# A change to a kernel

A Trainium2 kernel in raw Bass. Each change is traced through the code before it is run; then its result is given, and at the end why.

## The inputs

The reference program's inputs, by name, type and shape:

~~~text
L0_attn_x: float32 [8, 512, 128]
L0_attn_W1q: float32 [128, 128]
L0_attn_b1q: float32 [128]
L0_attn_W2q: float32 [128, 128]
L0_attn_b2q: float32 [128]
L0_attn_W1k: float32 [128, 128]
L0_attn_b1k: float32 [128]
L0_attn_W2k: float32 [128, 128]
L0_attn_b2k: float32 [128]
L0_attn_W1v: float32 [128, 128]
L0_attn_b1v: float32 [128]
L0_attn_W2v: float32 [128, 128]
L0_attn_b2v: float32 [128]
L0_attn_ln_w: float32 [128]
L0_attn_ln_b: float32 [128]
L0_ffn_w_gate: float32 [352, 128]
L0_ffn_w_up: float32 [352, 128]
L0_ffn_w_down: float32 [128, 352]
L1_attn_Wq: float32 [128, 1024]
L1_attn_bq: float32 [1024]
L1_attn_Wk: float32 [128, 64]
L1_attn_bk: float32 [64]
L1_attn_Wv: float32 [128, 64]
L1_attn_bv: float32 [64]
L1_attn_Wo: float32 [1024, 128]
L1_attn_bo: float32 [128]
L1_ffn_Wg: float32 [128, 8]
L1_ffn_bg: float32 [8]
L1_ffn_W1: float32 [8, 128, 512]
L1_ffn_b1: float32 [8, 512]
L1_ffn_W2: float32 [8, 512, 128]
L1_ffn_b2: float32 [8, 128]
~~~

## The kernel

This version passes the check below. Parts that the changes do not touch are left out, as marked.

~~~python
from contextlib import ExitStack
import numpy as np
import concourse.bass as bass
from concourse import mybir
F32 = mybir.dt.float32
F32R = mybir.dt.float32r
U32 = mybir.dt.uint32
ALU = mybir.AluOpType
ACT = mybir.ActivationFunctionType
X = mybir.AxisListType.X
P = 128
EPS = 1e-5
BLOCK = 16
FP4_MAX = 6.0
class Ring:
    def __init__(self, banks, order, base=None):
# ... lines 17 to 22 left out
    def at(self, name):
        bank, before = self.place[name]
        return bank, self.base(bank) + before
class Links:
    def __init__(self, engine, semaphore, base):
        self.engine, self.semaphore, self.base, self.count = engine, semaphore, base, 0
    def __call__(self, instruction, between=lambda: None):
        instruction.then_inc(self.semaphore, 1)
        self.count += 1
        value = self.base + self.count
        value = value if isinstance(value, int) else self.engine.snap(self.engine.to_reg(value))
        between()
        self.engine.wait_ge(self.semaphore, value)
def two_layers(nc, a, out):
    NB, S, D = a["L0_attn_x"].shape
    TT = S // P
    I0 = a["L0_ffn_w_gate"].shape[0]
    DK = a["L1_attn_Wk"].shape[1]
    H = a["L1_attn_Wq"].shape[1] // DK
    E = a["L1_ffn_Wg"].shape[1]
    HID = a["L1_ffn_W1"].shape[2]
    HC = HID // P
    IC = -(-I0 // P)
    IW = [min(P, I0 - P * c) for c in range(IC)]
    NBI, NBD = I0 // BLOCK, D // BLOCK
    SCALE0 = 1.0 / float(np.sqrt(np.float32(D * 256)))
    SCALE1 = 1.0 / float(np.sqrt(DK))
    assert (D, DK, TT, HC) == (P, 64, 4, 4) and H % 4 == 0
    ATT = H * TT
    STEPS = ATT + E * HC
    LAG = 3
    WIDE = 2
    PARTS = 4
    HEADS = 4
    LEAD = 3
    RAW = 6
# ... lines 59 to 72 stand in the diff
        return ("o", *divmod(k, TT)) if k < ATT else ("ye", *divmod(k - ATT, HC))
    def step_of(kind, n, c):
# ... lines 75 to 84 stand in the diff
        if LEAD < ahead <= H and c == 0:
            uses.append(("mx", ahead - 1, TT - 1))
        if ahead < H:
# ... lines 88 to 100 stand in the diff
            7: [("s0", j) for j in range(TT)], 9: ["o0"], 13: ["xqt"], 15: [("g0", i) for i in range(TT)],
            17: [("u0", 0)], 19: [("u0", 1), ("ht", 0)], 21: [("dn", 0), ("u0", 2), ("ht", 1)],
            23: [("dn", 1), ("u0", 3), ("ht", 2)], 25: [("dn", 2), ("ht", 3)], 27: [("dn", 3)],
        }.get(s, [])
    def pe_order(first, last):
        order = []
        for k in range(STEPS):
            order += small_uses(k)
            if k == TURN_AT and not first:
                order.append("yt")
# ... lines 111 to 121 stand in the diff
                                    for which in ((True, False), (False, False), (False, True)))
    wide_order = []
    for k in range(STEPS + LAG):
        if k >= LAG and job(k - LAG)[2] == 0:
            wide_order.append(job(k - LAG)[:2])
    OUTB = 2
    per_row_out = Ring(OUTB, wide_order).total
    scratch_g = nc.dram_tensor("gates_scratch", [E, S], F32, kind="Internal").ap()
    scratch_s = nc.dram_tensor("sums_scratch", [GROUP, S], F32, kind="Internal").ap()
    scratch_r = nc.dram_tensor("inverse_scratch", [GROUP, S], F32, kind="Internal").ap()
    ctx = ExitStack()
    with ctx:
        def sb(name, shape, dt=F32):
            return ctx.enter_context(nc.sbuf_tensor(name, shape, dt))
        def sem(name):
            return ctx.enter_context(nc.semaphore(name))
        w1_h, w1_l = sb("w1_h", [P, E, HID], F32R), sb("w1_l", [P, E, HID], F32R)
        w2_h, w2_l = sb("w2_h", [P, E * HC, P], F32R), sb("w2_l", [P, E * HC, P], F32R)
        wq_h, wq_l = sb("wq_h", [P, H, 2, DK], F32R), sb("wq_l", [P, H, 2, DK], F32R)
        wk_h, wk_l = sb("wk_h", [P, 2, DK], F32R), sb("wk_l", [P, 2, DK], F32R)
        wv_h, wv_l = sb("wv_h", [P, DK], F32R), sb("wv_l", [P, DK], F32R)
        wg_h, wg_l = sb("wg_h", [P, E], F32R), sb("wg_l", [P, E], F32R)
        wo = sb("wo", [P, H // 2, P])
        w0 = sb("w0", [P, 6, P])
        wg0, wu0 = sb("wg0", [P, I0]), sb("wu0", [P, I0])
        wd0 = sb("wd0", [P, IC, P])
        b0 = sb("b0", [P, 5])
        b2v_row, lnw_row, lnb_row = sb("b2v_row", [P, P]), sb("lnw_row", [P, P]), sb("lnb_row", [P, P])
        bq, bk = sb("bq", [P, H]), sb("bk", [P, 1])
        bv_row, bg_row = sb("bv_row", [P, DK]), sb("bg_row", [P, E])
        bo = sb("bo", [P, 1])
        b1, b2 = sb("b1", [P, E * HC]), sb("b2", [E, P])
        ident, causal = sb("ident", [P, P]), sb("causal", [P, P])
        earlier = sb("earlier", [P, E, E])
        ARENA = 7
        at = nc.sbuf_base + (-nc.sbuf_base) % 64
# ... lines 158 to 162 left out
        hid0, s0t, sg = over("hid0", [P, 3, S], 1), over("s0t", [P, TT, S], 1), over("sg", [P, TT, I0], 1)
# ... lines 164 to 172 left out
        x_h, x_l = sb("x_h", [P, S], F32R), sb("x_l", [P, S], F32R)
        next_h, next_l = over("next_h", [P, S], 0, F32R), over("next_l", [P, S], 6, F32R)
        k_hl, k_h1 = sb("k_hl", [P, S], F32R), sb("k_h1", [P, S], F32R)
        vf = t1[:, 0:TT * DK].rearrange("p (i d) -> p i d", i=TT)
        v_h, v_l = sb("v_h", [P, TT, P], F32R), sb("v_l", [P, TT, P], F32R)
        wide = sb("wide", [P, WIDE, S])
# ... lines 179 to 186 left out
        gp = sb("gp", [P, TT, E])
        gsel = sb("gsel", [P, TT, E])
        gcmp, geq = (t[:, 0:TT * E * E].rearrange("p (j o) -> p j o", o=E) for t in (t1, t2))
        gs = sb("gs", [P, 4, TT])
        gate_t = sb("gate_t", [E, S])
        prod = sb("prod", [P, S])
# ... lines 193 to 199 stand in the diff
        small_free = [sem(f"small_free{i}") for i in range(SMALL)]
        first_full, wide_full = sem("first_full"), sem("wide_full")
        lo_done, second_done = sem("lo_done"), sem("second_done")
        out_free = [sem(f"out_free{i}") for i in range(OUTB)]
        v_done = sem("v_done")
        k_rounded, xh_done, x_copied = sem("k_rounded"), sem("xh_done"), sem("x_copied")
        qh_done = sem("qh_done")
        m_loaded = [sem(f"m_loaded{i}") for i in range(2)]
        sums_stored, sums_loaded = sem("sums_stored"), sem("sums_loaded")
        inverted, inverse_stored = sem("inverted"), sem("inverse_stored")
        inv_loaded = [sem(f"inv_loaded{i}") for i in range(2)]
        normed = sem("normed")
        logits_ready, gate_exp = sem("logits_ready"), sem("gate_exp")
        gates_done, gates_stored = sem("gates_done"), sem("gates_stored")
        gate_loaded = [sem(f"gate_loaded{i}") for i in range(2)]
        y_ready, stored = sem("y_ready"), sem("stored")
        x1_done, x1_kept = sem("x1_done"), sem("x1_kept")
        x0_done, xq_done = sem("x0_done"), sem("xq_done")
# ... lines 218 to 224 stand in the diff
            pieces.append(("wq", n))
        for e in range(E):
            pieces += [("w1", e), ("w2", e)]
        w1_dram, w2_dram = a["L1_ffn_W1"], a["L1_ffn_W2"]
        def piece_source(kind, n):
            if kind == "wq":
                return a["L1_attn_Wq"][:, n * 512:(n + 1) * 512]
            if kind == "w1":
                return w1_dram[n]
            return w2_dram[n].rearrange("(c p) f -> p c f", p=P)
        def copies(w):
            return [w[..., d, :] for d in range(2)]
        def piece_parts(kind, n):
            if kind == "wq":
                return [copies(t[:, 8 * n:8 * n + 8]) for t in (wq_h, wq_l)]
            if kind == "w1":
                return [w1_h[:, n, :]], [w1_l[:, n, :]]
            return [[t[:, HC * n:HC * n + HC, :].rearrange("p c f -> p (c f)")] for t in (w2_h, w2_l)]
        def piece_staged(kind, n):
            src = staged(n)
            return src.rearrange("p (h d) -> p h d", d=DK) if kind == "wq" else src
# ... lines 246 to 253 stand in the diff
            i, before = ring.at(name)
            eng.wait_ge(free[i], before + 1)
        ring_end = Ring(SMALL, ["yt"], lambda i: ring_before.total[i] + first_row[i] + (NB - 2) * per_row[i]
                        + last_row[i])
        block = ctx.enter_context(nc.Block())
# ... lines 259 to 263 left out
        def rings(b, first, last):
            base = lambda i: ring_before.total[i] + (0 if first else b * per_row[i] + first_row[i] - per_row[i])
            return Ring(SMALL, pe_order(first, last), base), out_ring(b)
        def steps_before(b, first, k):
            return b * STEPS + (max(k, 0) if first else k)
        def out_ring(b):
# ... lines 270 to 302 stand in the diff
                dst = staged(n)
                if kind == "w2":
                    dst = dst.rearrange("p (c f) -> p c f", c=HC)
                sp.dma_start(dst, piece_source(kind, i)).then_inc(w_big[n % RAW], 16)
            class held:
                @staticmethod
                def wait_ge(semaphore, value):
                    value = value if isinstance(value, int) else sp.snap(sp.to_reg(value))
                    sp.wait_ge(ones_set, 2)
                    sp.wait_ge(semaphore, value)
            def store_m(ring, g):
                read_out(held, small_free, ring, ("mt", g))
                sp.dma_start(q_lm[DK:DK + 1, (2 * g) % HEADS:(2 * g) % HEADS + 2, :].bitcast(F32),
                             mrow[:, g % 2, :].bitcast(F32)).then_inc(m_loaded[g % 2], 16)
            def store_out(ring, b):
                read_out(held, small_free, ring, "yt")
                sp.dma_start(out[b].rearrange("(i p) d -> p i d", p=P), prod[:].rearrange("p (i d) -> p i d", i=TT))\
                  .then_inc(stored, 16)
            store_m(ring_before, 0)
            def row(b, first, last):
# ... lines 323 to 332 left out
                for k in range(STEPS):
                    h, c = divmod(k, TT)
                    for use in small_uses(k) + ([] if last else begin_uses(k)):
                        if use[0] == "mt":
                            store_m(ring, use[1])
                        if use == "gt":
                            for i in range(2):
                                held.wait_ge(gate_loaded[i], b * (E // 2) * 16)
                            read_out(held, small_free, ring, "gt")
                            sp.dma_start(scratch_g, gate_t[:]).then_inc(gates_stored, 16)
# ... lines 343 to 376 left out
                    if k == TURN_AT and not last:
                        held.wait_ge(x1_kept, b + 1)
                        sp.dma_start(xin[:], a["L0_attn_x"][b + 1].rearrange("(i p) d -> p i d", p=P))\
                          .then_inc(x_loaded, 16)
            rows_of(sp, row)
            store_out(ring_end, NB - 1)
            sp.wait_ge(stored, NB * 16)
        @block.gpsimd
        def _(pool):
            pool.memset(stage_gate, 0.0).then_inc(ones_set, 1)
            pool.memset(stage_up, 0.0).then_inc(ones_set, 1)
# ... lines 388 to 391 left out
            pool.affine_select(out=ident[:], in_=ident[:], compare_op=ALU.not_equal, fill=1.0, base=0,
                               pattern=[[-1, P]], channel_multiplier=1).then_inc(consts, 1)
            pool.affine_select(out=causal[:], in_=causal[:], compare_op=ALU.is_ge, fill=0.0, base=0,
                               pattern=[[1, P]], channel_multiplier=-1).then_inc(consts, 1)
            pool.affine_select(out=earlier[:], in_=earlier[:], compare_op=ALU.is_gt, fill=0.0, base=0,
# ... lines 397 to 402 stand in the diff
                    pool.tensor_tensor(part_l[:, k % PARTS, :], wide[:, k % WIDE, :],
                                       part_h[:, k % PARTS, :].bitcast(F32), ALU.subtract).then_inc(lo_done, 1)
# ... lines 405 to 411 stand in the diff
                then(ps_small[i]).then_inc(small_free[i], 1)
            def l0(ring, s):
                if s == 2:
                    drain(ring, "x0t", lambda ps: act.activation(x0t[:], ps[:], ACT.Identity))
                if s == 4:
                    for j, name in enumerate(("hq", "hk", "hv")):
                        drain(ring, name, lambda ps: act.activation(hid0[:, j, :], ps[:], ACT.Gelu, bias=b0[:, j:j + 1]))
                if s == 10:
                    drain(ring, "o0", lambda ps: act.activation(v0[:], ps[:].rearrange("p (i d) -> p i d", i=TT),
                                                                ACT.Identity))
                if s == 14:
                    drain(ring, "xqt", lambda ps: act.activation(xqt[:], ps[:], ACT.Identity))
                if s == 16:
                    for i in range(TT):
                        drain(ring, ("g0", i), lambda ps: act.activation(sg[:, i, :], ps[:, 0:I0], ACT.Silu))
                if s in (20, 22, 24, 26):
                    i = (s - 20) // 2
                    if i >= 2:
                        slot, m = ring.at(("dn", i - 2))
                        act.wait_ge(small_full[slot], m + 1)
                    last = IW[-1]
                    def out_of(ps):
                        act.activation(hqt[:, i % 2, 0:IC - 1, :],
                                       ps[:, 0:(IC - 1) * P].rearrange("p (c t) -> p c t", c=IC - 1), ACT.Identity)
                        return act.activation(hqt[0:last, i % 2, IC - 1, :], ps[0:last, (IC - 1) * P:IC * P],
                                              ACT.Identity)
                    drain(ring, ("ht", i), out_of)
            def round_q(ring, n, h, used):
                i, m = ring.at(("q", h))
                act.wait_ge(small_full[i], m + 1)
                act.wait_ge(first_full, used)
                act.activation(q_hh[:, h % HEADS, :], ps_small[i][:], ACT.Identity, bias=bq[:, h:h + 1])\
# ... lines 444 to 460 stand in the diff
            def split(n):
                kind, i = pieces[n]
                act.wait_ge(w_big[n % RAW], (n // RAW + 1) * 16)
# ... lines 464 to 474 stand in the diff
                    if n < 2:
                        w = (wg0, wu0)[n][:, P * c:P * c + IW[c]]
                        ps = ps_small[i][:, 0:IW[c]]
# ... lines 478 to 488 stand in the diff
            def row(b, first, last):
                ring, ring_out = rings(b, first, last)
                for k in range(STEPS):
                    h, c = divmod(k, TT)
                    kind, n, m = job(k)
                    act.wait_ge(first_full, b * STEPS + k + 1)
                    act.wait_ge(second_done, steps_before(b, first, k - PARTS + 1))
                    act.wait_ge(lo_done, steps_before(b, first, k - WIDE + 1))
                    for dst in (part_h[:, k % PARTS, :], wide[:, k % WIDE, :]):
                        if kind == "o":
                            ins = act.activation(dst, ps_first[k % 2][:], ACT.Exp, scale=SCALE1)
                        else:
# ... lines 501 to 513 stand in the diff
                        act.activation(gp[:], gp[:], ACT.Exp).then_inc(gate_exp, 1)
                    if c == TT - 1 and 1 <= h <= H:
                        o = h - 1
                        i, _ = ring_out.at(("o", o))
                        act.wait_ge(second_done, b * STEPS + step_of("o", o, TT))
                        act.wait_ge(normed, b * H + max(o - RAW + 1, 0))
                        act.activation(raw[:, o % RAW, :], ps_out[i][:], ACT.Identity)\
                           .then_inc(out_free[i], 1)
                    if k == WO_AT[0]:
                        drain(ring, ("wo", 0), lambda ps: act.activation(yacc[:], ps[:], ACT.Identity, bias=bo[:, 0:1]))
            rows_of(act, row)
        @block.vector
        def _(dve):
            def fp4(link, src, dst, blocks, last, tags=(None, None, None)):
                n = blocks * BLOCK
                v = lambda t: t.rearrange("p (b k) -> p b k", k=BLOCK)
                wide_ = lambda t: t.unsqueeze(2).to_broadcast([P, blocks, BLOCK])
                peak, scale, inverse = qs[:, 0, 0:blocks], qs[:, 1, 0:blocks], qs[:, 2, 0:blocks]
                link(dve.tensor_reduce(peak, v(src), X, ALU.max, apply_absolute_value=True))
                link(dve.tensor_scalar(scale, peak, 1.0 / FP4_MAX, 1e-12, ALU.mult, ALU.max))
                link(dve.reciprocal(inverse, scale))
                link(dve.tensor_scalar(inverse, inverse, 1.0 - 2.0 ** -22, None, ALU.mult))
                if tags[0] is not None:
                    yield tags[0]
                link(dve.tensor_tensor(v(t1[:, 0:n]), v(src), wide_(inverse), ALU.mult))
                link(dve.tensor_scalar(t2[:, 0:n].bitcast(U32), t1[:, 0:n].bitcast(U32), 0x7F800000, None,
                                       ALU.bitwise_and))
                if tags[1] is not None:
                    yield tags[1]
                link(dve.tensor_scalar(t2[:, 0:n], t2[:, 0:n], 1.0, 1.5 * 2.0 ** 22, ALU.max, ALU.mult))
                link(dve.tensor_tensor(t1[:, 0:n], t1[:, 0:n], t2[:, 0:n], ALU.add))
                link(dve.tensor_tensor(t1[:, 0:n], t1[:, 0:n], t2[:, 0:n], ALU.subtract))
                if tags[2] is not None:
                    yield tags[2]
                last(dve.tensor_tensor(v(dst), v(t1[:, 0:n]), wide_(scale), ALU.mult))
            def norm(link, dst, src, last, tag):
                for i in range(TT):
                    ins = dve.bn_stats(stats[:, i, :], src[:, i, :])
                link(ins, lambda: dve.wait_ge(consts, 5))
                for i in range(TT):
                    ins = dve.bn_aggr(mv[:, i, :], stats[:, i, :])
# ... lines 555 to 568 left out
                for i in range(TT):
                    ins = dve.tensor_scalar(dst[:, i, :], src[:, i, :], mv[:, i, 0:1], rs[:, 1, i:i + 1],
                                            ALU.subtract, ALU.mult)
                last(ins)
            def l0(ring, n, link):
                def full(name):
                    i, m = ring.at(name)
                    dve.wait_ge(small_full[i], m + 1)
# ... lines 577 to 581 left out
                yield from norm(link, xn, xin, lambda ins: ins.then_inc(x0_done, 1), 0)
                yield 2
                dve.wait_ge(x0_done, n + 1)
                quantise = fp4(link, xn[:].rearrange("p i d -> p (i d)"), xq[:], TT * NBD,
                               lambda ins: ins.then_inc(xq_done, 1), (2, 4, 8))
# ... lines 587 to 590 left out
                for j, name in enumerate(("qt", "kt")):
                    ps, free, _ = full(name)
                    dve.tensor_scalar(qk0[:, j, :], ps[:], b0[:, 3 + j:4 + j], None, ALU.add).then_inc(free, 1)
                ps, free, _ = full("v0")
# ... lines 595 to 597 left out
                for j in range(TT):
                    ps, free, _ = full(("s0", j))
                    last = dve.scalar_tensor_tensor(s0t[:, j, P * j:P * j + P], ps[:, P * j:P * j + P],
# ... lines 601 to 616 left out
                def down(i):
                    ps, free, m = full(("dn", i))
                    dve.tensor_tensor(xin[:, i, :], xin[:, i, :], ps[:, 0:P], ALU.add).then_inc(free, 1)
                for i in range(TT):
# ... lines 621 to 627 left out
                    dve.tensor_tensor(sg[:, i, :], sg[:, i, :], ps[:, 0:I0], ALU.mult).then_inc(free, 1)
                    dve.wait_ge(free, m)
                    yield from fp4(link, sg[:, i, :], sg[:, i, :], NBI, lambda ins: ins.then_inc(hq_done, 1),
# ... lines 631 to 636 left out
                yield from norm(link, xn, xin, lambda ins: ins.then_inc(x1_done, 1), 28)
            def lo_q(ring, n, h):
                i, m = ring.at(("q", h))
                dve.wait_ge(qh_done, n * H + h + 1)
                dve.scalar_tensor_tensor(q_lm[0:DK, h % HEADS, :], ps_small[i][0:DK, :], bq[0:DK, h:h + 1],
                                         q_hh[0:DK, h % HEADS, :].bitcast(F32), ALU.add, ALU.subtract)\
                   .then_inc(small_free[i], 1)
            def maximum(ring, h, j):
                i, m = ring.at(("mx", h, j))
                dve.wait_ge(small_full[i], m + 1)
                col = TT * (h % 2) + j
                dve.tensor_reduce(mneg[:, (h // 2) % 2, col:col + 1], ps_small[i][:], X, ALU.max, negate=True)\
                   .then_inc(small_free[i], 1)
            def copy_m(ring, n, g):
                i, m = ring.at(("mt", g))
                dve.wait_ge(small_full[i], m + 1)
                dve.wait_ge(m_loaded[g % 2], (n * (H // 4) + g // 2) * 16)
                dve.tensor_copy(mrow[:, g % 2, :], ps_small[i][0:2 * TT, 0:P]).then_inc(small_free[i], 1)
# ... lines 655 to 667 stand in the diff
                    if use == "v":
                        i, m = ring.at("v")
                        dve.wait_ge(small_full[i], m + 1)
                        dve.tensor_tensor(vf, ps_small[i][:, 0:TT * DK].rearrange("p (i d) -> p i d", i=TT),
                                          bv_row[:].unsqueeze(1).to_broadcast([P, TT, DK]), ALU.add)\
                           .then_inc(small_free[i], 1)
                        dve.wait_ge(small_free[i], m + 1)
                        link(dve.tensor_copy(v_h[:, :, 0:DK], vf))
                        dve.tensor_tensor(v_l[:, :, 0:DK], vf, v_h[:, :, 0:DK].bitcast(F32), ALU.subtract)\
                           .then_inc(v_done, 1)
                    if use[0] == "q":
                        lo_q(ring, n, use[1])
                    if use[0] == "mx":
# ... lines 681 to 712 stand in the diff
            read_out(dve, small_free, ring_before, "xt")
            assert link.count == N_BEGIN_LINKS
            def turned(ring, b):
                i, m = ring.at("yt")
                dve.wait_ge(small_full[i], m + 1)
                dve.wait_ge(x1_kept, b + 1)
                dve.tensor_tensor(prod[:].rearrange("p (i d) -> p i d", i=TT),
                                  ps_small[i][:].rearrange("p (i d) -> p i d", i=TT), x1[:], ALU.add)\
                   .then_inc(small_free[i], 1)
            def row(b, first, last):
                ring, ring_out = rings(b, first, last)
                link = Links(dve, dve_l1, b * N_L1_LINKS + N_BEGIN_LINKS)
                link0 = Links(dve, dve_l0, (b + 1) * N_L0_LINKS)
                dve.wait_ge(first_full, b * STEPS)
                dve.tensor_copy(x_h[:], next_h[:])
                dve.tensor_copy(x_l[:], next_l[:]).then_inc(x_copied, 1)
                over_e = lambda t: t.unsqueeze(2).to_broadcast([P, TT, E])
                def logits():
                    i, n = ring.at("gl")
                    dve.wait_ge(small_full[i], n + 1)
# ... lines 733 to 737 left out
                    dve.tensor_tensor(gp[:], gp[:], over_e(gs[:, 0, :]), ALU.subtract).then_inc(logits_ready, 1)
                def gates():
# ... lines 740 to 744 left out
                    for i in range(TT):
# ... lines 746 to 748 left out
                        last = dve.tensor_tensor(geq[:, E * i:E * i + E, :], other, this, ALU.is_equal)
# ... lines 750 to 764 left out
                def copy_gates():
                    i, n = ring.at("gt")
                    dve.wait_ge(small_full[i], n + 1)
                    dve.wait_ge(gates_stored, b * 16)
                    dve.tensor_copy(gate_t[:], ps_small[i][0:E, :]).then_inc(small_free[i], 1)
                def add_expert(link, ring_out, b, e):
                    i, n = ring_out.at(("ye", e))
                    dve.wait_ge(second_done, b * STEPS + step_of("ye", e, HC - 1) + 1)
                    dve.wait_ge(gate_loaded[e % 2], (b * (E // 2) + e // 2 + 1) * 16)
# ... lines 774 to 783 left out
                def finish(b):
                    add_expert(Links(dve, dve_last, b), out_ring(b), b, E - 1)
                    dve.tensor_tensor(acc[:], acc[:], yacc[:], ALU.add).then_inc(y_ready, 1)
                cuts, gate_cuts = l0(ring, b + 1, link0), gates()
                if not last:
                    next(cuts)
                for k in range(STEPS):
# ... lines 791 to 822 left out
                    if k in NORM_AT:
                        o = NORM_AT.index(k)
                        dve.wait_ge(inv_loaded[o % 2], (b * (H // 2) + o // 2 + 1) * 16)
                        if o == H // 2:
                            i, n = ring.at(("wo", 0))
                            dve.wait_ge(small_full[i], n + 1)
                        dve.tensor_tensor(on[DK * (o % 2):DK * (o % 2) + DK, (o // 2) % (H // 4), :],
                                          raw[0:DK, o % RAW, :], inv[0:DK, o % 2, :], ALU.mult).then_inc(normed, 1)
                    if k == WO_AT[1]:
                        i, n = ring.at(("wo", 1))
                        dve.wait_ge(small_full[i], n + 1)
                        read_out(dve, small_free, ring, ("wo", 0))
                        dve.tensor_tensor(yacc[:], yacc[:], ps_small[i][:], ALU.add).then_inc(small_free[i], 1)
# ... lines 836 to 844 left out
        def _(pe):
            def into(ring, name, fill):
                i, n = ring.at(name)
                pe.wait_ge(small_free[i], n)
                fill(ps_small[i]).then_inc(small_full[i], 1)
# ... lines 850 to 857 left out
            def l0(ring, n, s):
# ... lines 859 to 922 left out
            def query(ring, h, x_hi, x_lo):
                into(ring, ("q", h), lambda ps: three(ps[:], twice(wq_h[:, h]), twice(wq_l[:, h]), x_hi[:], x_lo[:]))
# ... lines 925 to 931 left out
            def by_token(x_hi, x_lo, w_h, w_l, n):
                def fill(ps):
                    for i in range(TT):
                        t = slice(P * i, P * i + P)
                        last = three(ps[:, n * i:n * i + n], x_hi[:, t], x_lo[:, t], w_h[:], w_l[:])
                    return last
                return fill
# ... lines 939 to 959 left out
            def second(b, k):
                kind, h, c = job(k)
# ... lines 962 to 972 left out
            def row(b, is_first, is_last):
                ring, ring_out = rings(b, is_first, is_last)
                def first(k):
                    pe.wait_ge(wide_full, steps_before(b, is_first, k - 1))
                    ps = ps_first[k % 2][:]
                    kind, h, c = job(k)
# ... lines 979 to 990 left out
                def project(half):
                    pe.wait_ge(normed, b * H + (half + 1) * (H // 2))
                    def fill(ps):
                        for g in range(H // 4):
                            last = pe.matmul(ps[:], wo[:, half * (H // 4) + g, :], on[:, g, :], start=(g == 0),
                                             stop=(half == 0 and g == H // 4 - 1))
                        if half:
                            last = pe.matmul(ps[:], b2[:], gate_t[:], start=False, stop=True)
                        return last
                    into(ring, ("wo", half), fill)
                def turn_gates(ps):
                    pe.wait_ge(gates_done, b + 1)
                    for i in range(TT):
                        last = pe.transpose(ps[0:E, P * i:P * i + P], gsel[:, i, :], ident[:])
                    return last
                for k in range(STEPS):
                    first(k)
                    if k < LAG and not is_first:
                        second(b - 1, STEPS + k - LAG)
# ... lines 1010 to 1023 stand in the diff
                        turn_output(ring, b - 1)
                    if k in WO_AT:
                        project(WO_AT.index(k))
# ... lines 1027 to 1041 stand in the diff
                        into(ring_before, ("wt", n, c),
                             lambda ps: pe.transpose(ps[:, 0:IW[c]], stage[0:IW[c], P * c:P * c + P],
                                                     ident[0:IW[c], 0:IW[c]]))
# ... lines 1045 to 1053 stand in the diff
            begun(ring_before, 0)
            rows_of(pe, row)
            turn_output(ring_end, NB - 1)
_OUT = ((8, 512, 128), "float32")
def kernel(**inputs):
# ... lines 1059 to 1062 left out
    laid = {name: _np.asarray(x) for name, x in inputs.items()}
    bq = laid["L1_attn_bq"].reshape(16, 64).T
    laid["L1_attn_bq"] = _np.concatenate([bq, bq], 0)
    bk = laid["L1_attn_bk"].reshape(64, 1)
    laid["L1_attn_bk"] = _np.concatenate([bk, bk], 0)
    laid["L1_ffn_b1"] = laid["L1_ffn_b1"].reshape(8 * 4, 128).T
# ... lines 1069 to 1079 left out
~~~

## The check

Each version is built for the chip and then run in the instruction-level simulator with its race detector on. The run must end, and the outputs must be finite and agree with the reference within bounds. A version can fail by a data race, a semaphore race, a deadlock, NaN or inf, wrong values, a read of memory that it has not written, or a refusal by the build. The simulator fills memory that was never written with NaN and refuses most reads of bytes that still belong to an earlier tile.

## Change 1, to the kernel above

~~~diff
--- before.py
+++ after.py
@@ -59,14 +59,12 @@
     GROUP = 4
     WO_AT = [ATT - 3 * TT + 2, ATT + 22]
     NORM_AT = [TT * (GROUP * (o // GROUP) + 7 + (o % GROUP) // 2) + 1 + 2 * (o % 2) for o in range(H)]
-    L0_AT = {1: 13, 2: 14, 3: 16, 4: 17, 5: 19, 7: 22, 9: 25, 10: 26, 13: 28, 14: 29, 15: 31, 16: 32}
-    for s in range(17, 29, 2):
-        L0_AT[s] = 34 + 2 * (s - 17)
-        L0_AT[s + 1] = L0_AT[s] + 1
+    L0_AT = {1: 16, 2: 17, 3: 18, 4: 18, 5: 20, 7: 23, 9: 26, 10: 27, 13: 28, 14: 29, 15: 31, 16: 31,
+             17: 33, 19: 38, 20: 39, 21: 43, 22: 44, 23: 48, 24: 49, 25: 53, 26: 54, 27: 56}
     L0_SLOTS = 29
-    L0_DVE = [9, 10, 11, 12, 14, 15, 17, 20, 23, 24, 27, 28, 29, 30, 31, 32] \
-        + [k for i in range(TT) for k in (35 + 4 * i, 36 + 4 * i, 37 + 4 * i)] + [51, 55, 56, 57, 58]
-    GATE_STEPS = [5, 6, 7, 8]
+    L0_DVE = [10, 12, 13, 15, 17, 18, 19, 21, 24, 25, 28, 29, 30, 31, 32, 33] \
+        + [k for i in range(TT) for k in (34 + 5 * i, 35 + 5 * i, 37 + 5 * i)] + [54, 57, 58, 59, 60]
+    GATE_STEPS = [6, 7, 9, 11]
     TURN_AT = 5
     GATES_AT = 20
     def job(k):
@@ -75,10 +73,8 @@
         return (TT if kind == "o" else HC) * n + c + (0 if kind == "o" else ATT)
     ADD_AT = {step_of("ye", e, HC - 1) + LAG + 1: e for e in range(E)}
     assert max(ADD_AT) - STEPS < TURN_AT
-    BEGIN_AT = {ATT + 2: "xt", ATT + 4: "k", ATT + 6: "v"}
-    for h in range(LEAD):
-        BEGIN_AT[ATT + 8 + 4 * h] = ("q", h)
-    BEGIN_AT[ATT + 22] = ("mt", 0)
+    BEGIN_AT = {ATT + 2: "xt", ATT + 5: "k", ATT + 8: ("q", 0), ATT + 10: "v", ATT + 12: ("q", 1),
+                ATT + 14: ("q", 2), ATT + 25: ("mt", 0)}
     def small_uses(k):
         (h, c), uses = divmod(k, TT), []
         ahead = h + LEAD
@@ -88,13 +84,13 @@
             uses.append(("q", ahead) if c == 0 else ("mx", ahead, c - 1))
         if c == 1 and h % 2 == 1 and h < H - 1:
             uses.append(("mt", (h + 1) // 2))
-        return uses + {1: ["gl"], 11: ["gt"]}.get(k, [])
+        return uses + {1: ["gl"], 12: ["gt"]}.get(k, [])
     def begin_uses(k):
         uses = [BEGIN_AT[k]] if k in BEGIN_AT else []
-        h, j = divmod(k - ATT - 10, TT)
+        h, j = divmod(k - ATT - 16, TT)
         return uses + ([("mx", h, j)] if 0 <= h < LEAD else [])
-    def l0_piece(k):
-        return next((s for s, at in L0_AT.items() if at == k), None)
+    def l0_pieces(k):
+        return [s for s, at in L0_AT.items() if at == k]
     def l0_uses(s):
         return {
             1: ["x0t"], 3: ["hq", "hk", "hv"], 5: ["qt", "kt", "v0"],
@@ -111,11 +107,14 @@
             if k in WO_AT:
                 order.append(("wo", WO_AT.index(k)))
             if not last:
-                order += l0_uses(l0_piece(k)) + begin_uses(k)
+                order += [u for s in l0_pieces(k) for u in l0_uses(s)] + begin_uses(k)
         return order
     SMALL = 4
-    setup_uses = [("wt", n, c) for n in range(3) for c in range(IC)]
-    before_uses = setup_uses + [u for s in range(L0_SLOTS) for u in l0_uses(s)] \
+    SPLIT_AT = 8
+    TURN_WEIGHT = {3: 0, 5: 1, 9: 2}
+    def weight_uses(s):
+        return [("wt", TURN_WEIGHT[s], c) for c in range(IC)] if s in TURN_WEIGHT else []
+    before_uses = [u for s in range(L0_SLOTS) for u in l0_uses(s) + weight_uses(s)] \
         + [u for k in range(STEPS) for u in begin_uses(k)]
     ring_before = Ring(SMALL, before_uses)
     first_row, per_row, last_row = (Ring(SMALL, pe_order(*which)).total
@@ -193,7 +192,7 @@
         bank = [ctx.enter_context(nc.psum_tensor(f"bank{i}", [P, S], F32)) for i in range(8)]
         ps_small, ps_first, ps_out = bank[0:SMALL], bank[4:6], bank[6:8]
         w_small, w_big, x_loaded = sem("w_small"), [sem(f"w_big{i}") for i in range(RAW)], sem("x_loaded")
-        w_fp4 = sem("w_fp4")
+        w_fp4, w_l0 = [sem(f"w_fp4_{i}") for i in range(3)], sem("w_l0")
         consts, ones_set = sem("consts"), sem("ones_set")
         split_h, split_l = sem("split_h"), sem("split_l")
         small_full = [sem(f"small_full{i}") for i in range(SMALL)]
@@ -218,7 +217,7 @@
         hq_done = sem("hq_done")
         wt_done, wq_done = sem("wt_done"), sem("wq_done")
         dve_l1, dve_l0, dve_set, dve_last = sem("dve_l1"), sem("dve_l0"), sem("dve_set"), sem("dve_last")
-        N_SMALL = 24
+        N_EARLY, N_SMALL = 14, 11
         N_BEGIN_LINKS, N_L1_LINKS, N_L0_LINKS = 1, 19, 91
         pieces = []
         for n in range(2):
@@ -246,8 +245,7 @@
         def staged(n):
             return raw[:, n % RAW, :]
         stage_k, stage_v, stage_g = acc[:, 0:DK], acc[:, DK:2 * DK], acc[:, 2 * DK:2 * DK + E]
-        stage_gate = sg[:, 0:2, :].rearrange("p a n -> p (a n)")[:, 0:IC * P]
-        stage_up = sg[:, 2:4, :].rearrange("p a n -> p (a n)")[:, 0:IC * P]
+        stage_gate, stage_up = wide[:, 0, 0:IC * P], wide[:, 1, 0:IC * P]
         stage_down = on[:, 0, 0:I0]
         fp4_stages = [(stage_gate, IC * NBD), (stage_up, IC * NBD), (stage_down, NBI)]
         def read_out(eng, free, ring, name):
@@ -270,33 +268,23 @@
             return Ring(OUTB, wide_order, lambda i: b * per_row_out[i])
         @block.sync
         def _(sp):
-            def small(dst, src):
-                sp.dma_start(dst, src).then_inc(w_small, 16)
+            def early(dst, src):
+                sp.dma_start(dst, src).then_inc(w_l0, 16)
             sp.dma_start(xin[:], a["L0_attn_x"][0].rearrange("(i p) d -> p i d", p=P)).then_inc(x_loaded, 16)
             sp.wait_ge(ones_set, 2)
-            for stage, src in ((stage_gate, a["L0_ffn_w_gate"]), (stage_up, a["L0_ffn_w_up"])):
+            for n, (stage, src) in enumerate(((stage_gate, a["L0_ffn_w_gate"]), (stage_up, a["L0_ffn_w_up"]))):
                 full = P * (IC - 1)
                 sp.dma_start(stage[:, 0:full].rearrange("p (c k) -> p c k", c=IC - 1),
-                             src[0:full, :].rearrange("(c p) k -> p c k", p=P)).then_inc(w_fp4, 16)
-                sp.dma_start(stage[0:IW[-1], full:], src[full:, :]).then_inc(w_fp4, 16)
-            sp.dma_start(stage_down, a["L0_ffn_w_down"]).then_inc(w_fp4, 16)
-            for n, w in enumerate(("W1q", "W1k", "W1v", "W2q", "W2k", "W2v")):
-                small(w0[:, n, :], a["L0_attn_" + w])
-            for n, w in enumerate(("b1q", "b1k", "b1v", "b2q", "b2k")):
-                small(b0[:, n:n + 1], a["L0_attn_" + w].rearrange("(p o) -> p o", o=1))
-            for t, w in ((b2v_row, "L0_attn_b2v"), (lnw_row, "L0_attn_ln_w"), (lnb_row, "L0_attn_ln_b"),
-                         (bv_row, "L1_attn_bv"), (bg_row, "L1_ffn_bg")):
-                small(t[:], a[w].partition_broadcast(P))
-            small(stage_k, a["L1_attn_Wk"])
-            small(stage_v, a["L1_attn_Wv"])
-            small(stage_g, a["L1_ffn_Wg"])
-            small(bo[:], a["L1_attn_bo"].rearrange("(p o) -> p o", o=1))
-            small(b2[:], a["L1_ffn_b2"])
-            small(b1[:], a["L1_ffn_b1"])
-            small(wo[:], a["L1_attn_Wo"].rearrange("(g p) f -> p g f", p=P))
-            small(bq[:], a["L1_attn_bq"])
-            assert 6 + 5 + 5 + 8 == N_SMALL
-            sp.dma_start(bk[:], a["L1_attn_bk"]).then_inc(w_small, 16)
+                             src[0:full, :].rearrange("(c p) k -> p c k", p=P)).then_inc(w_fp4[n], 16)
+                sp.dma_start(stage[0:IW[-1], full:], src[full:, :]).then_inc(w_fp4[n], 16)
+                for c, w in (((0, "W1q"), (1, "W1k"), (2, "W1v")), ((3, "W2q"), (4, "W2k"), (5, "W2v")))[n]:
+                    early(w0[:, c, :], a["L0_attn_" + w])
+                if n == 0:
+                    for c, w in enumerate(("b1q", "b1k", "b1v", "b2q", "b2k")):
+                        early(b0[:, c:c + 1], a["L0_attn_" + w].rearrange("(p o) -> p o", o=1))
+            for t, w in ((b2v_row, "L0_attn_b2v"), (lnw_row, "L0_attn_ln_w"), (lnb_row, "L0_attn_ln_b")):
+                early(t[:], a[w].partition_broadcast(P))
+            sp.dma_start(stage_down, a["L0_ffn_w_down"]).then_inc(w_fp4[2], 16)
             for n, (kind, i) in enumerate(pieces):
                 if n >= RAW:
                     sp.wait_ge(split_l, n - RAW + 1)
@@ -397,6 +385,16 @@
                                pattern=[[1, E], [-1, E]], channel_multiplier=0).then_inc(consts, 1)
             pool.memset(v_h[:, :, DK:].bitcast(F32), 1.0).then_inc(consts, 1)
             pool.memset(v_l[:, :, DK:].bitcast(F32), 0.0).then_inc(consts, 1)
+            pool.wait_ge(split_h, 1)
+            for hi, lo in zip(copies(wk_h), copies(wk_l)):
+                pool.tensor_tensor(lo, stage_k, hi.bitcast(F32), ALU.subtract)
+            pool.tensor_tensor(wv_l[:], stage_v, wv_h[:].bitcast(F32), ALU.subtract)
+            pool.tensor_tensor(wg_l[:], stage_g, wg_h[:].bitcast(F32), ALU.subtract)
+            for n, (kind, i) in enumerate(pieces):
+                pool.wait_ge(split_h, n + 2)
+                for hi, lo in zip(*piece_parts(kind, i)):
+                    ins = pool.tensor_tensor(lo, piece_staged(kind, n), hi.bitcast(F32), ALU.subtract)
+                ins.then_inc(split_l, 1)
             def row(b, first, last):
                 for k in range(STEPS):
                     pool.wait_ge(wide_full, b * STEPS + k + 1)
@@ -405,7 +403,19 @@
             rows_of(pool, row)
         @block.scalar
         def _(act):
-            act.wait_ge(w_small, (N_SMALL + 1) * 16)
+            def small(dst, src):
+                act.dma_start(dst, src).then_inc(w_small, 16)
+            small(stage_k, a["L1_attn_Wk"])
+            small(stage_v, a["L1_attn_Wv"])
+            small(stage_g, a["L1_ffn_Wg"])
+            for t, w in ((bv_row, "L1_attn_bv"), (bg_row, "L1_ffn_bg")):
+                small(t[:], a[w].partition_broadcast(P))
+            small(bo[:], a["L1_attn_bo"].rearrange("(p o) -> p o", o=1))
+            small(b2[:], a["L1_ffn_b2"])
+            small(b1[:], a["L1_ffn_b1"])
+            small(wo[:], a["L1_attn_Wo"].rearrange("(g p) f -> p g f", p=P))
+            small(bq[:], a["L1_attn_bq"])
+            small(bk[:], a["L1_attn_bk"])
             def drain(ring, name, then):
                 i, n = ring.at(name)
                 act.wait_ge(small_full[i], n + 1)
@@ -444,17 +454,10 @@
                    .then_inc(qh_done, 1)
             def begin(ring, n, k):
                 for use in begin_uses(k):
-                    if use == "xt":
-                        i, m = ring.at("xt")
-                        act.wait_ge(small_full[i], m + 1)
-                        act.wait_ge(x_copied, n)
-                        act.activation(next_h[:], ps_small[i][:], ACT.Identity).then_inc(xh_done, 1)
                     if use == "k":
                         i, m = ring.at("k")
                         act.wait_ge(small_full[i], m + 1)
                         act.activation(k_hl[:], ps_small[i][:], ACT.Identity, bias=bk[:, 0:1])\
-                           .then_inc(k_rounded, 1)
-                        act.activation(k_h1[0:DK, :], ps_small[i][0:DK, :], ACT.Identity, bias=bk[0:DK, 0:1])\
                            .then_inc(k_rounded, 1)
                     if use[0] == "q":
                         round_q(ring, n, use[1], (n - 1) * STEPS + ATT if ring is not ring_before else 0)
@@ -464,11 +467,7 @@
                 for hi in piece_parts(kind, i)[0]:
                     last = act.activation(hi, piece_staged(kind, n), ACT.Identity)
                 last.then_inc(split_h, 1)
-            for wk in copies(wk_h):
-                act.activation(wk, stage_k, ACT.Identity)
-            act.activation(wv_h[:], stage_v, ACT.Identity)
-            act.activation(wg_h[:], stage_g, ACT.Identity).then_inc(split_h, 1)
-            for n in range(3):
+            def turned_weight(n):
                 for c in range(IC):
                     i, k = ring_before.at(("wt", n, c))
                     act.wait_ge(small_full[i], k + 1)
@@ -478,11 +477,20 @@
                     else:
                         w, ps = wd0[0:IW[c], c, :], ps_small[i][0:IW[c], 0:P]
                     act.activation(w, ps, ACT.Identity).then_inc(small_free[i], 1)
-            for s in range(max(L0_SLOTS, len(pieces))):
-                if s < len(pieces):
-                    split(s)
-                if s < L0_SLOTS:
-                    l0(ring_before, s)
+            for s in range(L0_SLOTS):
+                if s == 4:
+                    act.wait_ge(w_l0, N_EARLY * 16)
+                l0(ring_before, s)
+                if s - 1 in TURN_WEIGHT:
+                    turned_weight(TURN_WEIGHT[s - 1])
+                if s == SPLIT_AT:
+                    act.wait_ge(w_small, N_SMALL * 16)
+                    for wk in copies(wk_h):
+                        act.activation(wk, stage_k, ACT.Identity)
+                    act.activation(wv_h[:], stage_v, ACT.Identity)
+                    act.activation(wg_h[:], stage_g, ACT.Identity).then_inc(split_h, 1)
+                if 0 <= s - SPLIT_AT < len(pieces):
+                    split(s - SPLIT_AT)
             act.wait_ge(split_l, len(pieces))
             for k in range(STEPS):
                 begin(ring_before, 0, k)
@@ -501,13 +509,13 @@
                             ins = act.activation(dst, ps_first[k % 2][:], ACT.Gelu_apprx_tanh,
                                                  bias=b1[:, HC * n + m:HC * n + m + 1])
                     ins.then_inc(wide_full, 1)
-                    if not last:
-                        l0(ring, l0_piece(k))
                     for use in small_uses(k):
                         if use[0] == "q":
                             o = use[1] - HEADS
                             round_q(ring, b, use[1], b * STEPS + (step_of("o", o, TT) if o >= 0 else 0))
                     if not last:
+                        for s in l0_pieces(k):
+                            l0(ring, s)
                         begin(ring, b + 1, k)
                     if k == 4:
                         act.wait_ge(logits_ready, b + 1)
@@ -655,13 +663,17 @@
             def begin(ring, n, k, link):
                 for use in begin_uses(k):
                     if use == "xt":
-                        i, _ = ring.at("xt")
+                        i, m = ring.at("xt")
+                        dve.wait_ge(small_full[i], m + 1)
+                        dve.tensor_copy(next_h[:], ps_small[i][:]).then_inc(xh_done, 1)
                         dve.wait_ge(xh_done, n + 1)
                         dve.tensor_tensor(next_l[:], ps_small[i][:], next_h[:].bitcast(F32), ALU.subtract)\
                            .then_inc(small_free[i], 1)
                     if use == "k":
-                        i, _ = ring.at("k")
-                        dve.wait_ge(k_rounded, 2 * n + 2)
+                        i, m = ring.at("k")
+                        dve.wait_ge(small_full[i], m + 1)
+                        dve.tensor_scalar(k_h1[0:DK, :], ps_small[i][0:DK, :], bk[0:DK, 0:1], None, ALU.add)
+                        dve.wait_ge(k_rounded, n + 1)
                         dve.scalar_tensor_tensor(k_hl[DK:, :], ps_small[i][DK:, :], bk[DK:, 0:1],
                                                  k_hl[DK:, :].bitcast(F32), ALU.add, ALU.subtract)\
                            .then_inc(small_free[i], 1)
@@ -681,32 +693,20 @@
                         maximum(ring, use[1], use[2])
                     if use[0] == "mt":
                         copy_m(ring, n, use[1])
-            def split(n):
-                dve.wait_ge(split_h, n + 2)
-                for hi, lo in zip(*piece_parts(*pieces[n])):
-                    last = dve.tensor_tensor(lo, piece_staged(pieces[n][0], n), hi.bitcast(F32), ALU.subtract)
-                last.then_inc(split_l, 1)
             link = Links(dve, dve_set, 0)
             link(dve.memset(k_h1[DK:DK + 1, :].bitcast(F32), 1.0))
-            dve.wait_ge(w_fp4, 5 * 16)
-            for stage, blocks in fp4_stages:
-                for _ in fp4(link, stage, stage, blocks, lambda ins: ins.then_inc(wq_done, 1)):
-                    pass
-            dve.wait_ge(split_h, 1)
-            for hi, lo in zip(copies(wk_h), copies(wk_l)):
-                dve.tensor_tensor(lo, stage_k, hi.bitcast(F32), ALU.subtract)
-            dve.tensor_tensor(wv_l[:], stage_v, wv_h[:].bitcast(F32), ALU.subtract)
-            link(dve.tensor_tensor(wg_l[:], stage_g, wg_h[:].bitcast(F32), ALU.subtract))
-            dve.wait_ge(consts, 5)
-            link = Links(dve, dve_l0, 0)
-            cuts = l0(ring_before, 0, link)
+            link0 = Links(dve, dve_l0, 0)
+            cuts = l0(ring_before, 0, link0)
             tag = next(cuts)
-            for s in range(max(L0_SLOTS, len(pieces))):
-                if s < len(pieces):
-                    split(s)
+            for s in range(L0_SLOTS):
                 while tag == s:
                     tag = next(cuts, None)
-            assert link.count == N_L0_LINKS, link.count
+                for n in {0: (0, 1), 8: (2,)}.get(s, ()):
+                    stage, blocks = fp4_stages[n]
+                    dve.wait_ge(w_fp4[n], (2, 2, 1)[n] * 16)
+                    for _ in fp4(link, stage, stage, blocks, lambda ins: ins.then_inc(wq_done, 1)):
+                        pass
+            assert link0.count == N_L0_LINKS, link0.count
             link = Links(dve, dve_l1, 0)
             for k in range(STEPS):
                 begin(ring_before, 0, k, link)
@@ -1010,14 +1010,17 @@
                     for use in small_uses(k):
                         if use[0] == "q":
                             if use[1] == LEAD:
-                                pe.wait_ge(x_copied, b + 1)
-                            query(ring, use[1], x_h, x_l)
+                                query(ring, use[1], next_h, next_l)
+                            else:
+                                if use[1] == LEAD + 1:
+                                    pe.wait_ge(x_copied, b + 1)
+                                query(ring, use[1], x_h, x_l)
                         elif use[0] == "mx":
                             scores_for_maximum(ring, b, use[1], use[2])
                         elif use[0] == "mt":
                             turn_maxima(ring, use[1])
                         elif use == "gl":
-                            into(ring, "gl", by_token(x_h, x_l, wg_h, wg_l, E))
+                            into(ring, "gl", by_token(next_h, next_l, wg_h, wg_l, E))
                         else:
                             into(ring, "gt", turn_gates)
                     if k == TURN_AT and not is_first:
@@ -1027,15 +1030,16 @@
                     if k >= LAG:
                         second(b, k - LAG)
                     if not is_last:
-                        l0(ring, b + 1, l0_piece(k))
+                        for s in l0_pieces(k):
+                            l0(ring, b + 1, s)
                         begin(ring, b + 1, k)
                 if not is_last:
                     begun(ring, b + 1)
                 else:
                     for k in range(STEPS - LAG, STEPS):
                         second(b, k)
-            pe.wait_ge(consts, 1)
-            for n, (stage, _) in enumerate(fp4_stages):
+            def turn_weight(n):
+                stage = fp4_stages[n][0]
                 pe.wait_ge(wq_done, n + 1)
                 for c in range(IC):
                     if n < 2:
@@ -1045,9 +1049,14 @@
                     else:
                         into(ring_before, ("wt", n, c),
                              lambda ps: pe.transpose(ps[0:IW[c], 0:P], stage[:, P * c:P * c + IW[c]], ident[:]))
-            pe.wait_ge(w_small, (N_SMALL + 1) * 16)
+            pe.wait_ge(consts, 1)
             for s in range(L0_SLOTS):
+                if s == 3:
+                    pe.wait_ge(w_l0, N_EARLY * 16)
                 l0(ring_before, 0, s)
+                if s in TURN_WEIGHT:
+                    turn_weight(TURN_WEIGHT[s])
+            pe.wait_ge(w_small, N_SMALL * 16)
             pe.wait_ge(split_l, len(pieces))
             for k in range(STEPS):
                 begin(ring_before, 0, k)
~~~

### Trace

1. Hunks in order.
   - `L0_AT`, `L0_DVE`, `GATE_STEPS`: layer-0 and gate step numbers.
   - `BEGIN_AT`, the mx offset (10 to 16) and gt (11 to 12): small-ring order.
   - `l0_pieces`: several pieces per step.
   - `SPLIT_AT`, `TURN_WEIGHT`, `weight_uses`: setup ring order.
   - `w_fp4` becomes three semaphores and `w_l0` is new.
   - `N_EARLY` is 14 and `N_SMALL` is 11.
   - Gate/up staging moves from `sg` to `wide`.
   - SP loads are regrouped.
   - Pool takes over the low-half splits; ACT issues the late small loads.
   - `next_h` and `k_h1[0:DK]` move from ACT to DVE; ACT setup is interleaved.
   - ACT runs `l0` after `round_q`.
   - DVE setup interleaves the fp4 weights.
   - PE uses `next_h`/`next_l` for query 3 and gl, and turns weights within setup.

2. Counts. Early loads are 6 of `w0`, 5 of `b0` and 3 rows, so 14. Late loads are Wk, Wv, Wg, two rows, bo, b2, b1, wo, bq and bk, so 11. Both semaphores are waited at the full sum, 224 and 176, so no partial sum is taken for a particular load. The fp4 waits are 32, 32 and 16, each on its own semaphore, matching 2, 2 and 1 loads.

3. Staging. Does anything write `wide` while it holds weights? Pool memsets it with `ones_set`, SP waits for 2 and loads, DVE waits `w_fp4[n]` and raises `wq_done`, and PE waits `wq_done, n + 1`. ACT writes `wide` only in `row`, after draining every wt bank, which follows the transposes. This closes.

4. Setup ring. PE at s=3 fills hq, hk, hv and then wt 0; ACT at s=4 drains hq, hk, hv and then `turned_weight(0)`. At s=5 and 9 the same holds with ACT at 6 and 10. DVE quantises weights 0 and 1 at s=0 and weight 2 at s=8, before PE needs weight 2 at s=9. Can `qs`, `t1`, `t2` be overwritten under the suspended `quantise`? At s=0 the generator stands at `yield 2`, before `quantise` is created. Its last tag is 8, and the `while tag == s` loop precedes the weights at s=8. The lines advancing it are left out, but the printed tags agree.

5. Splits. There are 2 + 16 = 18 pieces. ACT runs them at s=8 to 25, below `L0_SLOTS` = 29. Pool waits `split_h, 1`, then `n + 2` up to 19, and `split_l` ends at 18. SP reloads slot 0 at n=6 after `split_l` 1; ACT's split 6 waits `w_big[0]` at 32. Pool needs only ACT's high half, so no cycle. The operands lie in SBUF, and Pool's FIFO order puts `wk_l`, `wv_l` and `wg_l` before its later increments. PE waits for 18 before use.

6. Biases. Does DVE read `bk` before it lands? Its first use follows `small_full` of k, and PE waits `w_small` before any `begin`. ACT waits `w_l0` at s=4 before `b0`. DVE's `b0` and `b2v_row` reads follow PE's wait at s=3. Uses of `lnw_row` are in left-out lines, so nothing is claimed there.

7. `next_h` reuse. PE now reads it at k=0 (`("q", 3)`) and k=1 (gl). DVE's earliest layer-0 advance in the loop is k=10. `logits` waits gl's `small_full` and raises `logits_ready`, needed by ACT at k=4. The Trainium skill's TensorE page says matmuls complete in program order, so query 3 has finished as well. DVE rewrites `next_h` at step 66 only after `small_full` of xt, later in PE's queue. `x_copied` is waited at query 4, k=4, the first read of `x_h` in the row. This closes.

8. Row slots. Pieces 15 and 16 share k=31: PE fills four g0 banks, and ACT drains them in the same step, before `round_q` at k=32. So ACT's new order does not block there. At k=43 dn 0, u0 2 and ht 1 are filled; at k=44 an mx takes the fourth slot and q reuses dn 0's bank, freed by DVE's cut at 44. The old schedule had the same shape at 19 and 20 (qt, kt, v0, mx, then q against the cut at 20). The cut's place inside DVE's iteration is left out, so the new spacing is no tighter on the printed numbers. The first mx at ATT+16 follows q 0 at ATT+8; mt at ATT+25 follows head 1's last mx at ATT+23.

9. Gates. They advance at 6, 7, 9 and 11 and use `t1` and `t2` through `gcmp` and `geq`. Layer 0 advances at 10 and 12. The one at 10 starts `norm`; quantisation starts at or after 12, past the last gate step. gt is at 12. No overlap appears in printed lines.

10. xt. DVE waits `small_full`, copies `next_h` with `xh_done`, waits `xh_done, n + 1`, then subtracts. ACT no longer reads that bank, so it has one reader engine.

11. k. ACT keeps `act.wait_ge(small_full[i], m + 1)` and `act.activation(k_hl[:], ps_small[i][:], ...)`, raising `k_rounded` once. DVE now has `dve.wait_ge(small_full[i], m + 1)`, then `dve.tensor_scalar(k_h1[0:DK, :], ps_small[i][0:DK, :], bk[0:DK, 0:1], None, ALU.add)`, and only afterwards `dve.wait_ge(k_rounded, n + 1)`. Are the two PSUM reads ordered? Before, DVE waited `k_rounded, 2 * n + 2` ahead of its first read, so ACT had finished with the bank. Now both engines are released by the same `small_full` value.

12. Does another wait separate them? In setup, n=0: ACT waits `split_l` at 18 and then `small_full`; PE also waits `split_l` at 18 before k. DVE's preceding step is xt, whose `small_free` does not involve ACT. In row b at step 69, ACT's waits are `first_full`, `second_done` and `lo_done`; none names DVE's `tensor_scalar`, and DVE has no wait on ACT before it. The reads are unordered. ACT covers partitions 0 to 127 and DVE 0 to 63 of one bank, so quadrants 0 and 1 are shared. The Trainium skill's PSUM page states that a ScalarE read with a VectorE read on one bank × quadrant raises a collision and can return wrong data, reads against reads included.

13. The rest of k closes: `k_hl[DK:]` is rewritten after `k_rounded` n+1, and the freeing increment sits on the later DVE instruction, which covers `k_h1`. PE's earlier score reads of `k_h1` precede the k matmuls in its queue.

14. Weighing. Staging, splits, counts and `next_h` reuse close on printed waits. The one open fault is the k bank in steps 11 and 12, first met in setup when n=0: two engines read one PSUM bank with no order between them. Whether a given schedule overlaps them in time is possible rather than certain, and a detector concerned only with writes would let it by. The forecast is a PSUM bank conflict, counted as a data race.

Verdict before the run: it fails with a data race (chance of passing: 42 in 100).

### Result

The version failed with a data race.

~~~text
PsumBankConflict: PSUM bank conflict (core 0): Activation READ(bank3) and the earlier DVE READ(bank3) both use PSUM bank 3, partitions 0-31, and nothing orders them: the earlier instruction is DVE instruction #177 and engine Activation is only synchronized with DVE instructions through #176.
Prior Instruction I-4448 : DVE TensorScalarPtr wait:S[small_full3]>=10 out=[dt.float32r@k_h1_set:[[512, 64], [1, 512]]] in=[dt.float32@bank3_set:[[512, 64], [1, 512]], dt.float32@bk_set:[[1, 64], [1, 1]]] op0=AluOpType.add reverse0=False op1=AluOpType.bypass reverse1=False apply_transpose=False is_tensor_scalar_addr=False is_scalar_tensor_tensor=False is_tensor_tensor_scan=False negate_second_output=False 
Current Instruction I-2020 : ACT Activation wait:S[small_full3]>=10 out=[dt.float32r@k_hl_set:[[512, 128], [1, 512]]] in=[dt.float32@bank3_set:[[512, 128], [1, 512]], dt.float32@bk_set:[[1, 128], [1, 1]], 1, 0] func=ActivationFunctionType.Identity  update:S[k_rounded]++1
~~~

## Trying a fix

Steps 11 and 12 found it. ACT instruction I-2020 and DVE instruction I-4448 both wait only `small_full3` at 10, then read bank3 into `k_hl` and `k_h1`; partitions 0-31 overlap. The DVE read must follow `k_rounded` n + 1, as the subtraction already does.

~~~diff
--- before.py
+++ after.py
@@ -673,6 +673,6 @@
                         i, m = ring.at("k")
                         dve.wait_ge(small_full[i], m + 1)
+                        dve.wait_ge(k_rounded, n + 1)
                         dve.tensor_scalar(k_h1[0:DK, :], ps_small[i][0:DK, :], bk[0:DK, 0:1], None, ALU.add)
-                        dve.wait_ge(k_rounded, n + 1)
                         dve.scalar_tensor_tensor(k_hl[DK:, :], ps_small[i][DK:, :], bk[DK:, 0:1],
                                                  k_hl[DK:, :].bitcast(F32), ALU.add, ALU.subtract)\
~~~

ACT raises `k_rounded` when its only read of the bank completes, so both DVE reads now follow it, and the later one still frees the bank. The count stays one per row. ACT waits for nothing from this DVE branch before its read, so the swap adds no cycle. The remaining risk is a fault hidden behind this early stop, in the rescheduled rows or the `next_h` reuse, where some lines are left out. Chance of passing: 77 in 100.

The patched version passed the check.

The run confirms that the swapped wait cures the conflict, with no chip run of the patched version. The move of `k_h1` to DVE stays; only the overlap of the two reads goes. The kept `small_full` wait is redundant behind `k_rounded`. "The DVE read must follow `k_rounded`" is too strong: ACT could instead wait for DVE's read, through an added increment. The printed lines show no second place to mend.

## Why change 1 failed

The deciding rule is in the Trainium skill's PSUM page: two engines on one bank and 32-partition quadrant collide, ScalarE read against VectorE read included. Before the change ACT made both of its reads from its own queue, and DVE waited `k_rounded, 2 * n + 2` ahead of its first read. A chip whose two reads overlap would raise `PSUM_COLLISION` and mostly return wrong data.

The trace in hindsight. The trace's forecast was right, and steps 11 and 12 decided it. The first run settles step 14's doubt whether the detector takes two reads as a conflict. The wait value 10 on bank 3 also fits setup: with `IC` at 3 and the four banks taken in turn (the body of `Ring` is left out), k is the fortieth use in `before_uses`. Row 0 would wait for more, because its ring starts from `ring_before.total`.

Steps 4, 8 and 9 rested partly on left-out lines: where the `quantise` generator is advanced, where DVE's cut sits in its iteration, and the gate body. The patched version retains those schedules, so its pass shows that the check accepts them. Step 13 still holds after the repair. The trace named no second fault, and the run of the patched version showed none.

To carry over. When one of two reads of a PSUM bank moves from ScalarE to VectorE, and the two reads share a 32-partition quadrant, check that a completion wait of one engine stands before the other's first read. A shared wait on the producing matmul does not order them, and two reads that overlap in time collide too.
